# A change to a kernel

A Trainium2 kernel in raw Bass. Each change is traced through the code before it is run; then its result is given, and at the end why.

## The inputs

The reference program's inputs, by name, type and shape:

~~~text
L0_attn_x: float32 [8, 1024, 256]
L0_attn_phase: float32 [4, 256]
L0_attn_Wq: float32 [256, 1024]
L0_attn_bq: float32 [1024]
L0_attn_Wk: float32 [256, 1024]
L0_attn_bk: float32 [1024]
L0_attn_Wv: float32 [256, 1024]
L0_attn_bv: float32 [1024]
L0_attn_Wo: float32 [1024, 256]
L0_attn_bo: float32 [256]
L0_ffn_router_w: float32 [8, 256]
L0_ffn_router_b: float32 [8]
L0_ffn_temperature: float32 [1]
L0_ffn_wg: float32 [8, 256, 512]
L0_ffn_wp: float32 [8, 256, 512]
L0_ffn_wo: float32 [8, 512, 256]
~~~

## The kernel

This version passes the check below. Parts that the changes do not touch are left out, as marked.

~~~python
from contextlib import ExitStack
import concourse.bass as bass
from concourse import mybir
F32 = mybir.dt.float32
F32R = mybir.dt.float32r
I32 = mybir.dt.int32
ALU = mybir.AluOpType
ACT = mybir.ActivationFunctionType
AX = mybir.AxisListType
NB, S, D, H = 8, 1024, 256, 4
E, F = 8, 512
N = NB * S
NT = N // 128
NQ = NT // 4
NM = 2 * NT + E - 1
NW = NM + NM % 2
ITERS = 3
QE = 4
class Chain:
    def __init__(self, eng, sem):
        self.eng, self.sem, self.n = eng, sem, 0
    def __call__(self, ins):
        self.n += 1
        ins.then_inc(self.sem, 1)
        self.eng.wait_ge(self.sem, self.n)
def program(nc, x, phase, Wq, bq, Wk, bk, Wv, bv, Wo, bo, rw, rb, temp, wg, wp, wo, out):
    ctx = ExitStack()
    def sb(name, shape, dt=F32):
        return ctx.enter_context(nc.sbuf_tensor(name, shape, dt))
    def sem(name):
        return ctx.enter_context(nc.semaphore(name))
    with ctx:
        xf = x.rearrange("b s d -> (b s) d")
        of = out.rearrange("b s d -> (b s) d")
        xn_d = nc.dram_tensor("xn_d", [N, D], F32).ap()
        s_d = nc.dram_tensor("s_d", [N, D], F32).ap()
        u_d = nc.dram_tensor("u_d", [N, H * D], F32).ap()
        y_d = nc.dram_tensor("y_d", [2 * N + NM * 128, D], F32).ap()
        m_d = nc.dram_tensor("m_d", [128, 8192], F32).ap()
        brow_d = nc.dram_tensor("brow_d", [32, 128], F32).ap()
        WM = sb("WM", [128, 24576])
        X = WM[:, 0:NT * D].rearrange("p (n d) -> p n d", d=D)
        M_s = WM[:, 16384:24576].rearrange("p (k n) -> p k n", k=2)
        with nc.sbuf_tensor("OH", [128, 2048 + 16 * NW], F32R) as OH:
            pass
        AUX = sb("AUX", [128, 8192])
# ... lines 47 to 51 left out
        WH = sb("WH", [128, 2, 2048], F32R)
        WL = sb("WL", [128, 2, 2048], F32R)
        BR = sb("BR", [128, D])
        QT = WM[:, 0:16384].rearrange("p (x c n) -> p x c n", x=4, c=2)
        XB = sb("XB", [128, 4, D])
        XH = sb("XH", [128, 2, 512], F32R)
        XL = sb("XL", [128, 2, 512], F32R)
        XTJ = sb("XTJ", [128, 2, 4, 128])
        UN = sb("UN", [128, 3, 512])
        US = sb("US", [128, 3, 4, D])
        TM = sb("TM", [128, 512])
        AB = sb("AB", [128, 2, 512])
        AT = sb("AT", [128, 2, 128])
        AC = sb("AC", [128, 2, 128])
        AH = sb("AH", [128, 16])
        RO = AUX[:, 4496:5008].rearrange("p (a d) -> p a d", a=2)
        RO4 = AUX[:, 0:1024].rearrange("p (a d) -> p a d", d=D)
        XG = AUX[:, 0:512].rearrange("p (a d) -> p a d", a=2)
        XGT = AUX[:, 512:1024].rearrange("p (a k n) -> p a k n", a=2, k=2)
        GR = AUX[:, 1024:1536]
        HS = AUX[:, 1536:2560].rearrange("p (a f) -> p a f", a=2)
        HT = AB[:, :, :].rearrange("p a (c n) -> p a c n", c=4)
        YS = AUX[:, 2560:3072].rearrange("p (a d) -> p a d", a=2)
# ... lines 75 to 108 left out
        GP = sb("GP", [128, 4, 2, NQ])
        ioe_i = UN[:, 0, 128:136].bitcast(I32)
        ioe = sb("ioe", [128, E])
        rwT = big[0][:, 0:64].rearrange("p (k e) -> p k e", k=2)
        rwN, vecN = big[4][0:8, 0:256], big[3][0:32, 0:128]
        rb_b = sb("rb_b", [128, E])
# ... lines 115 to 117 left out
        SS = sb("SS", [128, 2, 16])
        SE = sb("SE", [128, 2, 16])
        SA = sb("SA", [128, 4, 16])
# ... lines 121 to 125 left out
        RT = AB
        RS = TM[:, :].rearrange("p (a n) -> p a n", a=2)
        ps = [ctx.enter_context(nc.psum_tensor(f"ps{i}", [128, 512], F32)) for i in range(8)]
        pXT, pS, pD = ps[3], ps[4:6], ps[7]
        def bank(g):
            q, c = divmod(g, 24)
            if c < 16:
                return ((0, 1, 2, 4, 5) if q <= QE else (0, 1, 2, 6, 7))[c % 5]
            return (c - 15) % 3
# ... lines 135 to 138 left out
        def pM(n):
            return ps[6][:, 256 * (n % 2):256 * (n % 2) + 256] if n < 4 * QE else ps[6 + n % 2][:, 0:256]
        bT, bH, bP, bG = ps[4:8]
        mb = ps[0], ps[1], ps[2], ps[4], ps[5]
        mG, mP, mX, mH, mY = ps[0:2], ps[2:4], ps[4], ps[5], ps[6:8]
        s_wv, s_wo, s_qk, s_vl, s_vt, s_sm = (sem(n) for n in ("s_wv", "s_wo", "s_qk", "s_vl", "s_vt", "s_sm"))
        s_x = [sem(f"s_x{i}") for i in range(NQ)]
# ... lines 146 to 152 left out
        s_var, s_sd, s_xn, s_xv = sem("s_var"), sem("s_sd"), sem("s_xn"), sem("s_xv")
        s_ln, s_rm, s_re, s_r = sem("s_ln"), sem("s_rm"), sem("s_re"), sem("s_r")
        s_rt, s_rtc, s_sc, s_rw0, s_rwl = (sem(n) for n in ("s_rt", "s_rtc", "s_sc", "s_rw0", "s_rwl"))
        s_sv, s_sa, s_sp = sem("s_sv"), sem("s_sa"), sem("s_sp")
# ... lines 157 to 188 left out
        def ro(n):
            return RO[:, n % 2, :] if n < 4 * QE else RO4[:, n % 4, :]
        def cs(q):
            if q < NQ - 1:
                return cY1, cY2, cN, cX
            return [M_s[:, i // 2, 2048 * (i % 2):2048 * (i % 2) + 1024].rearrange("p (i d) -> p i d", d=D)
                    for i in range(4)]
        def blk(ap, q):
            return ap[512 * q:512 * q + 512, :].rearrange("(i p) d -> p i d", p=128)
        def rows(ap, q):
            v = ap[S * (q // 2):S * (q // 2) + S, :].rearrange("(h z i r) d -> z h r i d", h=H, z=2, i=4)
            return v[q % 2]
        def halves(q):
            h = 2 * (q % 2)
            v = xn_d[S * (q // 2):S * (q // 2) + S, :].rearrange("(z p h) d -> p h z d", z=2, h=H)
            return v[:, h:h + 2, :, :]
# ... lines 205 to 207 left out
        def _(e):
# ... lines 209 to 226 left out
            def load_xb(q):
                e.wait_ge(s_x[q], 48)
                e.wait_ge(s_xt, 2 * q)
                for a in range(2):
                    e.dma_start(XB[:, 2 * a:2 * a + 2, :], halves(q)[:, a, :, :]).then_inc(s_xb, 16)
# ... lines 232 to 235 left out
            def write_u(q, c):
                w = 8 * q + c
                j = c // 2
                e.wait_ge(s_ca, 24 * q + 16 + c + 1)
                e.dma_start(u_out[q, j, :, 512 * (c % 2):512 * (c % 2) + 512], UN[:, w % 3, :]).then_inc(s_uw[w % 3], 16)
            def load_u(n):
                w = 8 * (n // 4) + 8
                for i in range(3):
                    e.wait_ge(s_uw[i], 16 * ((w - i + 2) // 3))
                if n >= 3:
                    e.wait_ge(s_mx, n - 2)
                e.dma_start(US[:, n % 3, :, :], u_in[n]).then_inc(s_us[n % 3], 16)
            def store_r(n):
                if n < 4 * QE:
                    e.wait_ge(s_pm, n + 1)
                    e.dma_start(s_d[128 * n:128 * n + 128, :], ro(n)).then_inc(s_rs[n % 2], 16)
            def store_c(q):
                e.wait_ge(s_ro, 4 * (q - QE) + 4)
                for h in range(H):
                    e.dma_start(rows(of, q)[h], cs(q)[3][h:128:4]).then_inc(s_o, 16)
            def load_c(q):
                y1, y2, xn, xx = cs(q)
                e.dma_start(y1, blk(y_d, q)).then_inc(s_cl, 16)
                e.dma_start(y2, blk(y_d[N:2 * N, :], q)).then_inc(s_cl, 16)
                e.dma_start(xn, blk(xn_d, q)).then_inc(s_cl, 16)
                if QE < q < NQ - 1:
                    e.wait_ge(s_o, 64 * (q - QE))
                for h in range(H):
                    e.dma_start(xx[h:128:4], rows(xf, q)[h]).then_inc(s_cl, 16)
            def load_e(k):
                if k:
                    e.wait_ge(s_es, 64 * k)
                e.dma_start(cE1, blk(y_d, k)).then_inc(s_e1, 16)
                e.dma_start(cE2, blk(y_d[N:2 * N, :], k)).then_inc(s_e1, 16)
                e.dma_start(cE3, blk(xn_d, k)).then_inc(s_e1, 16)
            def reload_e(k):
                e.wait_ge(s_eg, k + 1)
                e.dma_start(cE1, blk(s_d, k)).then_inc(s_e2, 16)
                for h in range(H):
                    e.dma_start(cE3[h:128:4], rows(xf, k)[h]).then_inc(s_e2, 16)
            def store_e(k):
                e.wait_ge(s_eo, k + 1)
                for h in range(H):
                    e.dma_start(rows(of, k)[h], cE3[h:128:4]).then_inc(s_es, 16)
            def results(q, q1):
                for n in range(4 * q - 4, 4 * q):
                    if n % 4 == 0:
                        load_u(n + 3)
                    store_r(n)
                    if q == QE == q1 and n % 4 == 1:
                        e.wait_ge(s_s, 4 * QE)
                        for x in range(E):
# ... lines 288 to 292 left out
            def segment(q0, q1):
                for q in range(q0, q1):
# ... lines 295 to 298 left out
                    for c in range(8):
                        write_u(q, c)
                        if q > q0:
                            if c == 3:
                                load_u(4 * q - 1)
                            elif c in (5, 7):
                                store_r(4 * q - 4 + (c - 5) // 2)
                    for i in range(3):
                        if i == 1 and q > q0:
                            store_r(4 * q - 2)
                        load_u(4 * q + i)
# ... lines 310 to 345 left out
        def _(e):
# ... lines 347 to 379 left out
            def marks(n):
                for k in range(2):
                    j = 2 * n + k
                    if j % 4 == 3:
                        continue
                    if j >= 16:
                        e.wait_ge(s_od, j - 15)
                    e.tensor_scalar(rank1h[:, j % 16, :], ior_f, slot_p[:, k, n:n + 1], mark[:, k, n:n + 1],
                                    ALU.is_equal, ALU.mult).then_inc(s_oa, 1)
# ... lines 389 to 391 left out
            for n in range(NT):
                marks(n)
                if n == 20:
                    xtj(2)
                    ch(e.iota(dum_i, [[1, NM]], base=2 * N + 256, channel_multiplier=NM))
                    e.tensor_copy(dum, dum_i).then_inc(s_dum, 1)
                elif n == 54:
                    xtj(3)
            e.wait_ge(s_gi, 1)
            for q in range(NQ):
                e.wait_ge(s_x[q], 48)
            for m in range(NM + 5):
                if m < NM:
                    if m >= 2:
                        e.wait_ge(s_gt, m - 1)
                    e.indirect_dma_start(XG[:, m % 2, :], None, xn_d,
                                         bass.IndirectOffsetOnAxis(gidx[:, m:m + 1], 0)).then_inc(s_g[m % 2], 16)
                if m >= 5:
                    e.wait_ge(s_ye, m - 4)
                    e.indirect_dma_start(y_d, bass.IndirectOffsetOnAxis(toks[:, m - 5:m - 4], 0),
                                         YS[:, (m - 5) % 2, :], None).then_inc(s_y[(m - 5) % 2], 16)
            def total(q):
                if q < QE:
                    e.wait_ge(s_e1, 48 * q + 48)
                    y1, y2, xn = cE1, cE2, cE3
                else:
                    e.wait_ge(s_cl, 112 * (q - QE + 1))
                    y1, y2, xn, _ = cs(q)
                for i in range(4):
                    for k, y in enumerate((y1, y2)):
                        ins = e.tensor_tensor(y[:, i, :], y[:, i, :], GP[:, i, k, q, None].broadcast_to([128, D]),
                                              ALU.mult)
                ch(ins)
                for i in range(4):
                    ins = e.tensor_tensor(y1[:, i, :], y1[:, i, :], y2[:, i, :], ALU.add)
                ch(ins)
                for i in range(4):
                    ins = e.tensor_tensor(y1[:, i, :], y1[:, i, :], xn[:, i, :], ALU.add)
                ins.then_inc(s_et if q < QE else s_ct, 1)
            def result(n):
                r, i = ro(n), n % 4
                _, y2, _, xx = cs(n // 4)
                e.wait_ge(s_pm, n + 1)
                e.wait_ge(s_cg, n // 4 - QE + 1)
                ch(e.tensor_tensor(r, r, y2[:, i, :], ALU.mult))
                e.tensor_tensor(xx[:, i, :], r, xx[:, i, :], ALU.add).then_inc(s_ro, 1)
            def finish(q):
                for n in range(4 * q, 4 * q + 4):
                    result(n)
            e.wait_ge(s_gp, 2)
            for q in range(QE, NQ + 1):
                if q < NQ:
                    xtj(q)
                if q > QE:
                    total(q - 1)
                if q in host:
                    total(host[q])
                if q > QE:
                    finish(q - 1)
        @block.scalar
        def _(e):
            ch = Chain(e, s_ac)
            e.dma_start(rwN, rw).then_inc(s_vl, 16)
            e.dma_start(vecN[0:8, :], phase.rearrange("h (c p) -> (h c) p", p=128)).then_inc(s_vl, 16)
            for i, v in enumerate((bq, bk, bv)):
                e.dma_start(vecN[8 * i + 8:8 * i + 16, :], v.rearrange("(c p) -> c p", p=128)).then_inc(s_vl, 16)
            e.dma_start(rb_b[:, :], rb.partition_broadcast(128)).then_inc(s_sm, 16)
            e.dma_start(tmp_b[:, 0:1], temp.partition_broadcast(128)).then_inc(s_sm, 16)
            e.dma_start(bo_b[:, :], bo.partition_broadcast(128)).then_inc(s_sm, 16)
            def deviation(g):
                e.wait_ge(s_var, g + 1)
                v = tA[:, 8 * g:8 * g + 8]
                e.activation(v, v, ACT.Sqrt, bias=eps[:, 0:1]).then_inc(s_sd, 1)
            def routed(i):
                e.wait_ge(s_rt, i + 1)
                if i >= 2:
                    e.wait_ge(s_rm, i - 1)
                e.activation(RT[:, i % 2, 0:512], (bT, bH)[i % 2][:, :], ACT.Copy).then_inc(s_rtc, 1)
            e.wait_ge(s_const, 3)
            deviation(0)
            for i in range(NT // 2):
                g = i // 4
                if i % 4 == 0:
                    e.wait_ge(s_ln, g + 1)
                elif i % 4 == 2 and g < 7:
                    deviation(g + 1)
                for n in (2 * i, 2 * i + 1)[:2 - i % 2]:
                    e.activation(X[:, n, :], X[:, n, :], ACT.Identity, bias=nmr[:, n:n + 1],
                                 scale=rstd[:, n:n + 1]).then_inc(s_xn, 1)
                if i:
                    routed(i - 1)
            routed(NT // 2 - 1)
            e.wait_ge(s_sinv, 1)
            e.activation(trig[:, 1, :], php[:, 1, :], ACT.Sin)
            e.activation(trig[:, 0, :], php[:, 2, :], ACT.Sin).then_inc(s_sina, 1)
            def xt(q, k):
                e.wait_ge(s_xt, 2 * q + k + 1)
                if q:
                    e.wait_ge(s_ch, 24 * q - 8)
                    e.wait_ge(s_xtj, 2 * q)
                e.activation(XH[:, k, :], pXT[:, :], ACT.Copy).then_inc(s_xtc, 1)
            xt(0, 0)
            for k in range(4):
                e.wait_ge(s_wvt, k + 1)
                e.activation(WvT[:, 2 * k:2 * k + 2, :].rearrange("p c n -> p (c n)"), ps[k % 3][:, :],
                             ACT.Copy).then_inc(s_wvtc, 1)
            sc, t, ex = big[0], big[1], big[2]
            side = {}
            def sink(it, k):
                o, i, f = ((ex, t, ACT.Exp), (sm[2], sm[1], ACT.Ln),
                           (ex, t, ACT.Exp), (sm[2], bP[:, 128:192], ACT.Ln))[k]
                if k == 3:
                    e.wait_ge(s_sp, 3 * it + 3)
                else:
                    e.wait_ge(s_sv, 6 * it + (1, 2, 5)[k])
                e.activation(o, i, f).then_inc(s_sa, 1)
            def sink_end():
                e.wait_ge(s_sv, 6 * ITERS + 1)
                e.activation(ex, sc, ACT.Exp).then_inc(s_sa, 1)
            fold = {0: (0, 1), 3: (0, 2), 6: (0, 3), 8: (1, 0), 10: (1, 1), 14: (1, 2), 16: (1, 3)}
            for c, a in {1: (2, 0), 3: (2, 1), 12: (2, 2), 17: (2, 3)}.items():
                side[c] = lambda a=a: sink(*a)
            side[18] = sink_end
            sink(0, 0)
            xt(0, 1)
            for j in range(18):
                e.wait_ge(s_m, j + 1)
                if j < 16:
                    k, g, jp = j // 8, j // 2 % 4, j % 2
                    if j == 8:
                        e.wait_ge(s_wsp, 4)
                    e.activation(M_s[:, k, :].rearrange("p (j g o) -> p j g o", j=4, g=4)[:, 2 * jp:2 * jp + 2, g, :],
                                 mb[j % 5][:, :].rearrange("p (j o) -> p j o", j=2), ACT.Copy).then_inc(s_mc, 1)
                else:
                    jp = j - 16
                    e.activation(c4[:, 512 * jp:512 * jp + 512], mb[j % 5][0:4, :], ACT.Copy).then_inc(s_mc, 1)
                if j in fold:
                    sink(*fold[j])
            def silu(q):
                if q < QE:
                    e.wait_ge(s_et, q + 1)
                    e.activation(cE2, cE1, ACT.Silu).then_inc(s_eg, 1)
                else:
                    e.wait_ge(s_ct, q - QE + 1)
                    y1, y2, _, _ = cs(q)
                    e.activation(y2, y1, ACT.Silu).then_inc(s_cg, 1)
            def segment(q0, q1):
                if q0 == 0:
                    for q in range(NQ):
                        e.wait_ge(s_x[q], 48)
                for q in range(q0, q1):
                    for c in range(24):
                        e.wait_ge(s_ch, 24 * q + c + 1)
                        b = ps[bank(24 * q + c)][:, :]
                        if c < 16:
                            x, i = c // 8, c % 8
                            e.activation(QT[:, 2 * x, i % 2, :].rearrange("p (t h) -> p t h", h=H)[:, :, i // 2], b,
                                         ACT.Identity, bias=bcs[:, x, 0, i:i + 1],
                                         scale=trig[:, 0, i:i + 1]).then_inc(s_ca, 1)
                        else:
                            w = 8 * q + c - 16
                            if w >= 3:
                                e.wait_ge(s_uw[w % 3], 16 * (w // 3))
                            e.activation(UN[:, w % 3, :], b, ACT.Copy).then_inc(s_ca, 1)
                        if 24 * q + c in side:
                            side[24 * q + c]()
                        if q > QE and c == 18:
                            silu(q - 1)
                        if q + 1 < q1 and c in (17, 20):
                            xt(q + 1, c // 20)
                    for i in range(4):
                        n = 4 * q + i
                        e.wait_ge(s_sub, n + 1)
                        e.activation(SE[:, n % 2, :], SS[:, n % 2, :], ACT.Exp, scale=1.0 / 16).then_inc(s_exp, 1)
                        if i == 1 and q in host:
                            silu(host[q])
                if q1 == NQ:
                    silu(NQ - 1)
            e.wait_ge(s_trig, 1)
            segment(0, QE)
            def gt(m):
                e.wait_ge(s_gt, m + 1)
                if m >= 2:
                    e.wait_ge(s_u, m - 1)
                e.activation(XGT[:, m % 2, :, :].rearrange("p k n -> p (k n)"), mX[:, 0:256],
                             ACT.Copy).then_inc(s_gtc, 1)
            def relu(m):
                e.wait_ge(s_u, m + 1)
                if m >= 1:
                    e.wait_ge(s_h, m)
                e.activation(GR[:, :], mG[m % 2][:, :], ACT.Relu).then_inc(s_gr, 1)
            def ht(m):
                e.wait_ge(s_ht, m + 1)
                if m >= 2:
                    e.wait_ge(s_dn, m - 1)
                e.activation(HT[:, m % 2, :, :].rearrange("p c n -> p (c n)"), mH[:, :], ACT.Copy).then_inc(s_htc, 1)
            def ye(m):
                e.wait_ge(s_dn, m + 1)
                if m >= 2:
                    e.wait_ge(s_y[m % 2], 16 * (m // 2))
                e.activation(YS[:, m % 2, :], mY[m % 2][:, 0:256], ACT.Copy).then_inc(s_ye, 1)
            gt(0)
            for m in range(NM + 2):
                if m < NM:
                    relu(m)
                if m + 1 < NM:
                    gt(m + 1)
                if 1 <= m <= NM:
                    ht(m - 1)
                if m >= NM:
                    xt(QE, m - NM)
                if m >= 2:
                    ye(m - 2)
            segment(QE, NQ)
        @block.tensor
        def _(e):
            e.wait_ge(s_const, 1)
            e.wait_ge(s_vl, 80)
            e.transpose(bP[:, 0:32], vecN, ident[0:32, 0:32])
            for k in range(2):
                mm = e.transpose(bP[:, 32 + 8 * k:40 + 8 * k], rwN[:, 128 * k:128 * k + 128], ident[0:8, 0:8])
            mm.then_inc(s_vt, 1)
            def turned():
                e.wait_ge(s_wv, 16)
                for i in range(4):
                    if i >= 3:
                        e.wait_ge(s_wvtc, i - 2)
                    for c in range(2):
                        for k in range(2):
                            col = 128 * (2 * i + c)
                            mm = e.transpose(ps[i % 3][:, 256 * c + 128 * k:256 * c + 128 * k + 128],
                                             Wv_s[:, k, col:col + 128], ident[:, :])
                    mm.then_inc(s_wvt, 1)
            def rt(i):
                if i >= 2:
                    e.wait_ge(s_rtc, i - 1)
                e.wait_ge(s_xn, 2 * i + 2 - (i + 1) // 2)
                if i % 2:
                    e.wait_ge(s_xv, (i + 1) // 2)
                for n in range(2):
                    for k in range(2):
                        mm = e.transpose((bT, bH)[i % 2][:, 256 * k + 128 * n:256 * k + 128 * n + 128],
                                         X[:, 2 * i + n, 128 * k:128 * k + 128], ident[:, :])
                mm.then_inc(s_rt, 1)
            def rmm(i):
                e.wait_ge(s_rtc, i + 1)
                g, a = i // 4, 32 * (i % 4)
                if a == 0 and g >= 3:
                    e.wait_ge(s_re, g - 2)
                for k in range(2):
                    mm = e.matmul(ps[g % 3][a:a + 32, 0:256], rwT[:, k, :], RT[:, i % 2, 256 * k:256 * k + 256],
                                  start=(k == 0), stop=(k == 1))
                mm.then_inc(s_rm, 1)
            def back(g):
                e.wait_ge(s_re, g + 1)
                if g >= 2:
                    e.wait_ge(s_sc, g - 1)
                for n in range(2):
                    mm = e.transpose((bP, bG)[g % 2][:, 128 * n:128 * n + 128], RS[:, g % 2, 128 * n:128 * n + 128], ident[:, :])
                mm.then_inc(s_r, 1)
            for i in range(NT // 2 + 1):
                if i < NT // 2:
                    rt(i)
                if i == 1:
                    e.wait_ge(s_rwl, 2)
                if i >= 1:
                    rmm(i - 1)
                if i >= 6 and i % 4 == 2:
                    back(i // 4 - 1)
            back(7)
            e.wait_ge(s_const, 3)
            side = {}
            def sink(it, k):
                e.wait_ge(s_sv, 6 * it + (3, 4, 6)[k])
                if k == 0:
                    mm = e.transpose(bP[0:64, 0:128], sm[3], ident[:, :])
                elif k == 1:
                    mm = e.matmul(bP[:, 256:320], ones[0:64, :], sm[5][0:64, :], start=True, stop=True)
                else:
                    mm = e.matmul(bP[:, 128:192], ones[:, :], sm[6], start=True, stop=True)
                mm.then_inc(s_sp, 1)
            def sink_end():
                e.wait_ge(s_sv, 6 * ITERS + 2)
                e.matmul(bG[:, :], upper, big[5], start=True, stop=True)
                e.matmul(bP[:, :], ones[:, :], big[5], start=True, stop=True).then_inc(s_sp, 1)
            fold = {3: (0, 0), 4: (0, 1), 7: (0, 2), 13: (1, 0), 14: (1, 1), 17: (1, 2)}
            for c, a in {9: (2, 0), 12: (2, 1), 17: (2, 2)}.items():
                side[c] = lambda a=a: sink(*a)
            side[24 + 1] = sink_end
            def xt(q, k):
                n = 2 * q + k
                if q and k == 0:
                    e.wait_ge(s_xb, 32 * q)
                if n:
                    e.wait_ge(s_xtd, n)
                src = XB if q else X
                for i in range(4):
                    mm = e.transpose(pXT[:, 128 * i:128 * i + 128], src[:, i, 128 * k:128 * k + 128], ident[:, :])
                mm.then_inc(s_xt, 1)
            xt(0, 0)
            turned()
            xt(0, 1)
            e.wait_ge(s_wvtc, 4)
            e.wait_ge(s_wo, 32)
            for j in range(18):
                if j >= 5:
                    e.wait_ge(s_mc, j - 4)
                jp = j % 2
                wo_r = Wo_s[jp].rearrange("p (j c) o -> p c j o", c=2)
                for c in range(2):
                    if j < 16:
                        k, g = j // 8, j // 2 % 4
                        mm = e.matmul(mb[j % 5][:, :], WvT[:, 2 * g + c, 128 * k:128 * k + 128], wo_r[:, c, :, :],
                                      start=(c == 0), stop=(c == 1))
                    else:
                        mm = e.matmul(mb[j % 5][0:4, :], bvT[:, c:8:2], wo_r[:, c, :, :],
                                      start=(c == 0), stop=(c == 1))
                mm.then_inc(s_m, 1)
                if j in fold:
                    sink(*fold[j])
            def ring(n):
                o = prior[n]
                if o is not None:
                    e.wait_ge(s_ca, o + 1)
                    e.wait_ge(s_cd, 16 * (o // 24) + min(o % 24 + 1, 16))
                if bank(n) >= 6:
                    e.wait_ge(s_pm, 4 * (n // 24) - 4)
                elif bank(n) >= 4 and n >= 24:
                    e.wait_ge(s_sm1, 4 * (n // 24))
                return ps[bank(n)]
            def scores(n):
                if n >= 2:
                    e.wait_ge(s_sm1, n - 1)
                for c in range(4):
                    col = 128 * (4 * (n % 4) + c)
                    for x in range(2):
                        for h in range(2):
                            mm = e.matmul(pS[n % 2][:, 128 * c:128 * c + 128], QT[:, x, h, col:col + 128],
                                          QT[:, 2 + x, h, col:col + 128], start=(x == h == 0), stop=(x == h == 1))
                mm.then_inc(s_s, 1)
            def mix(n):
                e.wait_ge(s_atc, n + 1)
                e.wait_ge(s_ub, n + 1)
                if n == 0:
                    e.wait_ge(s_disp, 1)
                else:
                    e.wait_ge(s_pm, n if n <= 4 * QE else n - 1)
                for c in range(4):
                    mm = e.matmul(pM(n)[32 * c:32 * c + 32, :],
                                  AT[:, n % 2, 32 * c:32 * c + 32], US[:, n % 3, c, :], start=True, stop=True)
                mm.then_inc(s_mx, 1)
            def place(js):
                for j in js:
                    e.wait_ge(s_oa, 3 * (j // 4) + min(j % 4, 2) + 1)
                    e.wait_ge(s_ob, 2 * (j // 4) + (2 if j % 4 == 3 else 1))
                    e.matmul(pD[:, 0:NW], rank1h[:, j % 16, :], tile1h[:, j % 16, :],
                             start=(j == 0), stop=(j == 2 * NT - 1)).then_inc(s_od, 1)
            def weigh():
                e.wait_ge(s_sel, 1)
                gv = gate.rearrange("p k (b h z) -> p k b h z", b=NB, h=H)
                for i in range(4):
                    for h in range(H):
                        mm = e.matmul(pD[:, 32 * i:32 * i + 32], seli[:, h, i, :], gv[:, :, :, h, :],
                                      start=(h == 0), stop=(h == 3))
                mm.then_inc(s_gp, 1)
            def segment(q0, q1):
                for q in range(q0, q1):
                    e.wait_ge(s_xtc, 2 * q + 2)
                    e.wait_ge(s_xtd, 2 * q + 2)
                    for c in range(24):
                        b = ring(24 * q + c)
                        if c < 16:
                            for k in range(2):
                                for w, xx in ((WH, XH), (WH, XL), (WL, XH)):
                                    mm = e.matmul(b[:, :], w[:, k, 128 * c:128 * c + 128], xx[:, k, :],
                                                  start=(k == 0 and w is WH and xx is XH), stop=(k == 1 and w is WL))
                        else:
                            if c == 16:
# ... lines 770 to 772 left out
                            a = c - 16
                            if q == QE and a % 2 == 0:
                                e.wait_ge(s_ml[a // 2], 16)
                            for k in range(2):
# ... lines 777 to 781 left out
                        place(lists.get((q, c), ()))
                        if q > q0 and c in (18, 20, 22, 23):
                            if c == 18:
                                e.wait_ge(s_ca, 24 * q + 16)
                                e.wait_ge(s_cd, 16 * q + 16)
                            mix(4 * q - 4 + (18, 20, 22, 23).index(c))
                        if q + 1 < q1 and c in (17, 20):
                            xt(q + 1, c // 20)
                    e.wait_ge(s_ca, 24 * q + 16)
# ... lines 791 to 802 left out
            def gt(m):
                e.wait_ge(s_g[m % 2], 16 * (m // 2 + 1))
                if m >= 1:
                    e.wait_ge(s_gtc, m)
                for k in range(2):
                    mm = e.transpose(mX[:, 128 * k:128 * k + 128], XG[:, m % 2, 128 * k:128 * k + 128], ident[:, :])
                mm.then_inc(s_gt, 1)
            regs = [e.alloc_register(f"eo{i}") for i in range(4)]
            def up(m):
                e.reg_load(regs[m % 4], eoff[0:1, m:m + 1])
                off[m] = e.snap(regs[m % 4], min_val=0, max_val=7 * 1024)
                e.wait_ge(s_gtc, m + 1)
                if m >= 2:
                    e.wait_ge(s_h, m - 1)
                for b, base in ((mG[m % 2], 0), (mP[m % 2], 16384)):
                    for k in range(2):
                        mm = e.matmul(b[:, :], XGT[:, m % 2, k, :], WM[:, bass.ds(off[m] + (base + 512 * k), 512)],
                                      start=(k == 0), stop=(k == 1))
                mm.then_inc(s_u, 1)
            def ht(m):
                e.wait_ge(s_h, m + 1)
                if m >= 1:
                    e.wait_ge(s_htc, m)
                for c in range(4):
                    mm = e.transpose(mH[:, 128 * c:128 * c + 128], HS[:, m % 2, 128 * c:128 * c + 128], ident[:, :])
                mm.then_inc(s_ht, 1)
            def down(m):
                if m == 0:
                    e.wait_ge(s_wol, 16 * E)
                e.wait_ge(s_htc, m + 1)
                if m >= 2:
                    e.wait_ge(s_ye, m - 1)
                for c in range(4):
                    mm = e.matmul(mY[m % 2][:, 0:256], HT[:, m % 2, c, :],
                                  WM[:, bass.ds(off[m] + (8192 + 256 * c), 256)], start=(c == 0), stop=(c == 3))
                mm.then_inc(s_dn, 1)
            e.wait_ge(s_wgl, 32 * E)
            e.wait_ge(s_eoff, 1)
            e.wait_ge(s_gi, 1)
            e.wait_ge(s_pm, 4 * QE)
            e.wait_ge(s_ca, 24 * QE)
            gt(0)
            for m in range(NM + 2):
                if m < NM:
                    up(m)
                if m + 1 < NM:
                    gt(m + 1)
                if 1 <= m <= NM:
                    ht(m - 1)
                if m >= NM:
                    xt(QE, m - NM)
                if m >= 2:
                    down(m - 2)
            e.wait_ge(s_h, NM)
            segment(QE, NQ)
        @block.vector
        def _(e):
            ch = Chain(e, s_vc)
            TWO_PI_HI, TWO_PI_LO = 6.28125, 0.0019353071795864769
            MAGIC = 12582912.0
            PI = 3.1415925
            t0, r, t2 = php[:, 0, :], php[:, 1, :], php[:, 2, :]
            def angles():
                ch(e.tensor_scalar(t0, pht, 0.15915494309189535, None, ALU.mult))
                ch(e.tensor_scalar(t0, t0, MAGIC, None, ALU.add))
                ch(e.tensor_scalar(t0, t0, -MAGIC, None, ALU.add))
                ch(e.scalar_tensor_tensor(r, t0, -TWO_PI_HI, pht, ALU.mult, ALU.add))
                ch(e.scalar_tensor_tensor(r, t0, -TWO_PI_LO, r, ALU.mult, ALU.add))
                ch(e.tensor_scalar(r, r, -PI, PI, ALU.max, ALU.min))
                ch(e.scalar_tensor_tensor(t2, r, -1.0, r, ALU.mult, ALU.max))
                e.tensor_scalar(t2, t2, -1.0, 1.5707963267948966, ALU.mult, ALU.add).then_inc(s_sinv, 1)
            def rotations():
                e.wait_ge(s_sina, 1)
                for a in range(2):
                    for b in range(2):
                        ins = e.tensor_tensor(bcs[:, a, b, :], bqk[:, a, :], trig[:, b, :], ALU.mult)
                ins.then_inc(s_trig, 1)
            e.wait_ge(s_const, 1)
            e.tensor_reduce(maskt[:, :], ident[:, :].rearrange("p (t h) -> p t h", h=H), AX.X, ALU.add)
            ch(e.tensor_reduce(maskr[:, :], ident[:, :].rearrange("p (r a) -> p r a", a=16), AX.X, ALU.add))
            ch(e.tensor_reduce(mask8[:, :], maskt[:, :].rearrange("p (a t) -> p t a", t=8), AX.X, ALU.add))
            def stats(q):
                e.wait_ge(s_x[q], 16)
                for i in range(4):
                    ins = e.bn_stats(st[:, 4 * q + i, :], X[:, 4 * q + i, :])
                return ins
            def moments(g):
                o = slice(8 * g, 8 * g + 8)
                e.tensor_tensor(mean[:, o], st[:, o, 1], st[:, o, 4], ALU.add)
                ch(e.tensor_tensor(rstd[:, o], st[:, o, 1], st[:, o, 4], ALU.subtract))
                e.tensor_tensor(tA[:, o], st[:, o, 2], st[:, o, 5], ALU.add)
                e.tensor_scalar(mean[:, o], mean[:, o], 0.5, None, ALU.mult)
                ch(e.scalar_tensor_tensor(rstd[:, o], rstd[:, o], 0.25, rstd[:, o], ALU.mult, ALU.mult))
                e.scalar_tensor_tensor(tA[:, o], tA[:, o], 1.0 / D, rstd[:, o], ALU.mult, ALU.add).then_inc(s_var, 1)
            def scales(g):
                o = slice(8 * g, 8 * g + 8)
                e.wait_ge(s_sd, g + 1)
                ch(e.reciprocal(rstd[:, o], tA[:, o]))
                e.scalar_tensor_tensor(nmr[:, o], mean[:, o], -1.0, rstd[:, o], ALU.mult, ALU.mult).then_inc(s_ln, 1)
            def routed(g):
                e.wait_ge(s_rm, 4 * g + 4)
                if g >= 2:
                    e.wait_ge(s_r, g - 1)
                e.tensor_copy(RS[:, g % 2, :], ps[g % 3][:, 0:256]).then_inc(s_re, 1)
            def scored(g):
                e.wait_ge(s_r, g + 1)
                e.tensor_tensor(SC[:, 64 * g:64 * g + 64].rearrange("p (a n e) -> p n a e", a=4, n=2),
                                (bP, bG)[g % 2][:, 0:256].rearrange("p (n a e) -> p n a e", n=2, a=4)[:, :, :, 0:E],
                                rb_b[:, None, None, :].broadcast_to([128, 2, 4, E]), ALU.add).then_inc(s_sc, 1)
            def split(i):
                w, k = i // 2, i % 2
                cols = slice(1024 * w, 1024 * w + 1024)
                e.wait_ge(s_qk, 64)
                ch(e.tensor_copy(WH[:, k, cols], Wst[w][k]))
                e.tensor_tensor(WL[:, k, cols], Wst[w][k], WH[:, k, cols].bitcast(F32), ALU.subtract).then_inc(s_wsp, 1)
            sc, t, ex, oh1, oh2, sel, tT, cum, one, pos = big[0:10]
            SC = big[1]
            m64, s64, l64, cm, cmx, dg, cs = sm[0:7]
            def ne(a):
                return a.rearrange("p (n e) -> p n e", e=E)
            def bie(a):
                return a.rearrange("p (b i e) -> p b i e", b=NB, i=8)
            def over_e(a):
                return a[:, :, None].broadcast_to([128, NT, E])
            def over_n(a):
                return a[:, None, :].broadcast_to([128, NT, E])
            def over_i(a):
                return a.rearrange("p (b e) -> p b e", e=E)[:, :, None, :].broadcast_to([128, NB, 8, E])
            side = {}
            e.wait_ge(s_io, 1)
            ch(e.tensor_copy(iom[:, :], iom_i[:, 0:NM]))
            ch(e.tensor_copy(ioe[:, :], ioe_i))
            ch(e.tensor_copy(iom_f, iom_i[:, :]))
            ch(e.tensor_copy(ior_f, ior_i[:, :]))
            ch(e.memset(one, 1.0))
            ch(e.tensor_scalar(mark.bitcast(I32), mark.bitcast(I32), 16, None, ALU.logical_shift_left))
            e.wait_ge(s_vt, 1)
            e.wait_ge(s_rw0, 1)
            e.tensor_copy(vec[:, :, :].rearrange("p a c -> p (a c)"), bP[:, 0:32]).then_inc(s_rwl, 1)
            e.tensor_copy(rwT[:, :, 0:E], bP[:, 32:48].rearrange("p (k e) -> p k e", k=2)).then_inc(s_rwl, 1)
            for g in range(8):
                stats(2 * g)
                if g >= 3:
                    scored(g - 3)
                if g >= 2:
                    routed(g - 2)
                ch(stats(2 * g + 1))
                moments(g)
                scales(g)
                for n in (8 * g + 3, 8 * g + 7):
                    e.wait_ge(s_ln, g + 1)
                    e.tensor_scalar(X[:, n, :], X[:, n, :], rstd[:, n:n + 1], nmr[:, n:n + 1],
                                    ALU.mult, ALU.add).then_inc(s_xv, 1)
                if g == 2:
                    e.wait_ge(s_sm, 16 * 3)
                    ch(e.tensor_scalar(tmp_b[:, 0:1], tmp_b[:, 0:1], 0.1, None, ALU.max))
                    ch(e.reciprocal(tmp_b[:, 1:2], tmp_b[:, 0:1]))
            angles()
            scored(5)
            routed(6)
            scored(6)
            routed(7)
            scored(7)
            e.wait_ge(s_sc, 8)
            ch(e.tensor_scalar(sc, SC, tmp_b[:, 1:2], None, ALU.mult))
            def sink(it, k):
                if k == 0:
                    ch(e.tensor_reduce(m64, ne(sc), AX.X, ALU.max))
                    e.tensor_tensor(ne(t), ne(sc), over_e(m64), ALU.subtract).then_inc(s_sv, 1)
                elif k == 1:
                    e.wait_ge(s_sa, 4 * it + 1)
                    e.tensor_reduce(s64, ne(ex), AX.X, ALU.add).then_inc(s_sv, 1)
                elif k == 2:
                    e.wait_ge(s_sa, 4 * it + 2)
                    ch(e.tensor_tensor(ne(sc), ne(t), over_e(l64), ALU.subtract))
                    e.tensor_reduce(cm, sc.rearrange("p (b i e) -> p b e i", b=NB, i=8), AX.X,
                                    ALU.max).then_inc(s_sv, 1)
                elif k == 3:
                    e.wait_ge(s_sp, 3 * it + 1)
                    ch(e.tensor_reduce(cmx[0:64, 0:1], bP[0:64, 0:128], AX.X, ALU.max))
                    e.tensor_scalar(dg[0:64, :], ident[0:64, 0:64], cmx[0:64, 0:1], None, ALU.mult).then_inc(s_sv, 1)
                elif k == 4:
                    e.wait_ge(s_sp, 3 * it + 2)
                    e.tensor_tensor(bie(t), bie(sc), over_i(bP[:, 256:320]), ALU.subtract).then_inc(s_sv, 1)
                elif k == 5:
                    e.wait_ge(s_sa, 4 * it + 3)
                    e.tensor_reduce(cs, ex.rearrange("p (b i e) -> p b e i", b=NB, i=8), AX.X,
                                    ALU.add).then_inc(s_sv, 1)
                else:
                    e.wait_ge(s_sa, 4 * it + 4)
                    ins = e.tensor_tensor(bie(sc), bie(t), over_i(l64), ALU.subtract)
                    if it + 1 < ITERS:
                        ch(ins)
                        sink(it + 1, 0)
                    else:
                        ins.then_inc(s_sv, 1)
            for c, a in {2: (2, 1), 4: (2, 2), 8: (2, 3), 11: (2, 4), 13: (2, 5), 17: (2, 6)}.items():
                side[c] = lambda a=a: sink(*a)
            v1, v2, f1, den, rec = sm[7:12]
            def top(g, v, f, oh):
                ch(e.tensor_reduce(v, ne(g), AX.X, ALU.max))
                ch(e.tensor_tensor(ne(t), ne(g), over_e(v), ALU.is_equal))
                ch(e.tensor_tensor(ne(t), ne(t), over_n(ioe[:, :]), ALU.mult))
                ch(e.tensor_reduce(f, ne(t), AX.X, ALU.max))
                ch(e.tensor_tensor(ne(oh), over_n(ioe[:, :]), over_e(f), ALU.is_equal))
            def gates():
                e.wait_ge(s_sa, 4 * ITERS + 1)
                ch(e.tensor_reduce(s64, ne(ex), AX.X, ALU.add))
                ch(e.tensor_scalar(s64, s64, 1e-8, None, ALU.add))
                ch(e.reciprocal(m64, s64))
                ch(e.tensor_tensor(ne(ex), ne(ex), over_e(m64), ALU.mult))
            def top1():
                top(ex, v1, f1, oh1)
                ch(e.scalar_tensor_tensor(sc, oh1, -4.0, ex, ALU.mult, ALU.add))
            def top2():
                top(sc, v2, f1, oh2)
                e.tensor_tensor(sel, oh1, oh2, ALU.add).then_inc(s_sv, 1)
                ch(e.tensor_tensor(den, v1, v2, ALU.add))
                ch(e.tensor_scalar(den, den, 1e-8, None, ALU.add))
                ch(e.reciprocal(rec, den))
                e.tensor_tensor(gate[:, 0, :], v1, rec, ALU.mult)
                e.tensor_tensor(gate[:, 1, :], v2, rec, ALU.mult)
            def ranks():
                e.wait_ge(s_sp, 3 * ITERS + 1)
                ch(e.tensor_copy(tT.rearrange("p (e n) -> p e n", e=E), bP[:, :].rearrange("p (n e) -> p e n", e=E)))
                ch(e.tensor_tensor_scan(cum, one, tT, 0.0, ALU.mult, ALU.add))
                ch(e.tensor_tensor(t, cum, tT, ALU.subtract))
                c8 = cum.rearrange("p (e n) -> p e n", e=E)[:, :, NT - 1]
                e8 = t.rearrange("p (e n) -> p e n", e=E)[:, :, 0]
                cnt, ntf, tend, tst, off = (sm[12][:, 8 * i:8 * i + 8] for i in range(5))
                ch(e.tensor_tensor(cnt, c8, e8, ALU.subtract))
                ch(e.tensor_scalar(i8[:, 0, :], cnt, 127.0, None, ALU.add))
                ch(e.tensor_scalar(i8[:, 1, :], i8[:, 0, :], 7, None, ALU.arith_shift_right))
                ch(e.tensor_copy(ntf, i8[:, 1, :]))
                ch(e.tensor_tensor_scan(tend, one[:, 0:8], ntf, 0.0, ALU.mult, ALU.add))
                ch(e.tensor_tensor(tst, tend, ntf, ALU.subtract))
                ch(e.scalar_tensor_tensor(off, tst, 128.0, e8, ALU.mult, ALU.subtract))
                ch(e.tensor_tensor(ne(pos), ne(bG[:, :]), t.rearrange("p (e n) -> p n e", e=E), ALU.add))
                ch(e.tensor_tensor(ne(pos), ne(pos), over_n(off), ALU.add))
            def slotted(k, oh):
                p = sm[13].bitcast(I32)
# ... lines 1044 to 1055 left out
            def experts():
                tend = sm[12][:, 16:24]
                em3 = em.rearrange("p (m e) -> p m e", e=7)
                ch(e.tensor_tensor(em3, iom[:, :, None].broadcast_to([128, NM, 7]),
                                   tend[:, None, 0:7].broadcast_to([128, NM, 7]), ALU.is_ge))
                ch(e.tensor_reduce(iom[:, :], em3, AX.X, ALU.add))
                e.tensor_scalar(eoff[:, 0:NM], iom[:, :], 1024.0, None, ALU.mult).then_inc(s_eoff, 1)
# ... lines 1063 to 1069 left out
            def xt(q, k):
                e.wait_ge(s_xtc, 2 * q + k + 1)
                e.tensor_tensor(XL[:, k, :], pXT[:, :], XH[:, k, :].bitcast(F32), ALU.subtract).then_inc(s_xtd, 1)
# ... lines 1073 to 1087 left out
            def g4(a, n):
                return a[:, n % 2, :].rearrange("p (c g) -> p c g", g=H)
            diag = maskt[:, None, :, None].broadcast_to([128, 4, 32, H])
            def soft_a(n):
                e.wait_ge(s_s, n + 1)
                e.tensor_tensor(TM[:, :].rearrange("p (c t g) -> p c t g", c=4, g=H),
                                pS[n % 2][:, :].rearrange("p (c t g) -> p c t g", c=4, g=H), diag,
                                ALU.mult).then_inc(s_sm1, 1)
                e.wait_ge(s_sm1, n + 1)
                ch(e.tensor_reduce(g4(SS, n), TM[:, :].rearrange("p (c t g) -> p c g t", c=4, g=H), AX.X, ALU.add))
                ch(e.tensor_reduce(sx[:, 0, :], g4(SS, n), AX.X, ALU.max))
                e.tensor_tensor(g4(SS, n), g4(SS, n), sx[:, 0, :, None].broadcast_to([128, 4, 4]),
                                ALU.subtract).then_inc(s_sub, 1)
            def soft_b(n):
                e.wait_ge(s_exp, n + 1)
                ch(e.tensor_reduce(sx[:, 1, :], g4(SE, n), AX.X, ALU.add))
                ch(e.reciprocal(sx[:, 2, :], sx[:, 1, :]))
                e.tensor_tensor(SA[:, n % 4, :].rearrange("p (c g) -> p c g", g=H), g4(SE, n),
                                sx[:, 2, :, None].broadcast_to([128, 4, 4]), ALU.mult).then_inc(s_sa2, 1)
# ... lines 1107 to 1122 left out
            def biased(n):
                if n == 0:
                    e.wait_ge(s_b3, 16 * 8)
                e.wait_ge(s_us[n % 3], 16 * (n // 3 + 1))
                u = US[:, n % 3, :, :]
                e.tensor_tensor(u, u, BR[:, None, :].broadcast_to([128, 4, D]), ALU.add).then_inc(s_ub, 1)
            def mixed(n):
                e.wait_ge(s_mx, n + 1)
                if 2 <= n < 4 * QE:
                    e.wait_ge(s_rs[n % 2], 16 * (n // 2))
                if n >= 4 * QE + 4:
                    e.wait_ge(s_ro, n - 4 * QE - 3)
                e.tensor_tensor(ro(n), pM(n), bo_b[:, :], ALU.add).then_inc(s_pm, 1)
            def early(k):
                e.wait_ge(s_e2, 80 * k + 80)
                ch(e.tensor_tensor(cE1, cE1, cE2, ALU.mult))
                e.tensor_tensor(cE3, cE1, cE3, ALU.add).then_inc(s_eo, 1)
            def marks(gs):
                e.wait_ge(s_disp, 1)
                for g in gs:
                        if g >= 4:
                            e.wait_ge(s_od, 4 * g - 12)
                        e.tensor_tensor(tile1h[:, 4 * (g % 4):4 * (g % 4) + 4, :].rearrange("p (n k) m -> p n k m", k=2),
                                        iom_f[:, None, None, :].broadcast_to([128, 2, 2, NW]),
                                        slot_m[:, :, 2 * g:2 * g + 2].rearrange("p k n -> p n k")[:, :, :, None]
                                        .broadcast_to([128, 2, 2, NW]), ALU.is_equal).then_inc(s_ob, 1)
                        e.tensor_scalar(rank1h[:, (4 * g + 3) % 16, :], ior_f, slot_p[:, 1, 2 * g + 1:2 * g + 2],
                                        mark[:, 1, 2 * g + 1:2 * g + 2], ALU.is_equal, ALU.mult).then_inc(s_ob, 1)
# ... lines 1151 to 1171 left out
            def segment(q0, q1):
# ... lines 1173 to 1178 left out
                for q in range(q0, q1):
                    for c in range(24):
                        if c < 16:
                            e.wait_ge(s_ca, 24 * q + c + 1)
                            x, i = c // 8, c % 8
                            e.tensor_scalar(QT[:, 2 * x + 1, i % 2, :].rearrange("p (t h) -> p t h", h=H)[:, :, i // 2],
                                            ps[bank(24 * q + c)][:, :], bqk[:, x, i:i + 1], trig[:, 1, i:i + 1],
                                            ALU.add, ALU.mult).then_inc(s_cd, 1)
                        if 24 * q + c in side:
# ... lines 1188 to 1195 left out
                        if (q, c) in firsts:
                            marks(firsts[q, c])
                        if q - 1 in host and c == 8:
                            early(host[q - 1])
                        if q + 1 < q1 and c in (17, 20):
                            xt(q + 1, c // 20)
                    if q == QE - 1:
# ... lines 1203 to 1230 left out
_INS = ['L0_attn_x', 'L0_attn_phase', 'L0_attn_Wq', 'L0_attn_bq', 'L0_attn_Wk', 'L0_attn_bk', 'L0_attn_Wv',
        'L0_attn_bv', 'L0_attn_Wo', 'L0_attn_bo', 'L0_ffn_router_w', 'L0_ffn_router_b', 'L0_ffn_temperature',
        'L0_ffn_wg', 'L0_ffn_wp', 'L0_ffn_wo']
def kernel(**inputs):
# ... lines 1235 to 1240 left out
    for name in _INS:
        a = _np.ascontiguousarray(inputs[name])
        arrays[f"in_{name}_dram"] = a
        args.append(nc.dram_tensor(f"in_{name}_dram", a.shape, _mybir.dt.from_np(a.dtype), kind="ExternalInput").ap())
    o = nc.dram_tensor("out_0_dram", (NB, S, D), _mybir.dt.float32, kind="ExternalOutput").ap()
# ... lines 1246 to 1249 left out
~~~

## The check

Each version is built for the chip and then run in the instruction-level simulator with its race detector on. The run must end, and the outputs must be finite and agree with the reference within bounds. A version can fail by a data race, a semaphore race, a deadlock, NaN or inf, wrong values, a read of memory that it has not written, or a refusal by the build. The simulator fills memory that was never written with NaN and refuses most reads of bytes that still belong to an earlier tile.

## Change 1, to the kernel above

~~~diff
--- before.py
+++ after.py
@@ -636,10 +636,10 @@
             def rmm(i):
                 e.wait_ge(s_rtc, i + 1)
                 g, a = i // 4, 32 * (i % 4)
-                if a == 0 and g >= 3:
-                    e.wait_ge(s_re, g - 2)
+                if a == 0 and g >= 4:
+                    e.wait_ge(s_re, g - 3)
                 for k in range(2):
-                    mm = e.matmul(ps[g % 3][a:a + 32, 0:256], rwT[:, k, :], RT[:, i % 2, 256 * k:256 * k + 256],
+                    mm = e.matmul(ps[g % 4][a:a + 32, 0:256], rwT[:, k, :], RT[:, i % 2, 256 * k:256 * k + 256],
                                   start=(k == 0), stop=(k == 1))
                 mm.then_inc(s_rm, 1)
             def back(g):
@@ -903,7 +903,7 @@
                 e.wait_ge(s_rm, 4 * g + 4)
                 if g >= 2:
                     e.wait_ge(s_r, g - 1)
-                e.tensor_copy(RS[:, g % 2, :], ps[g % 3][:, 0:256]).then_inc(s_re, 1)
+                e.tensor_copy(RS[:, g % 2, :], ps[g % 4][:, 0:256]).then_inc(s_re, 1)
             def scored(g):
                 e.wait_ge(s_r, g + 1)
                 e.tensor_tensor(SC[:, 64 * g:64 * g + 64].rearrange("p (a n e) -> p n a e", a=4, n=2),
@@ -942,10 +942,6 @@
             e.tensor_copy(rwT[:, :, 0:E], bP[:, 32:48].rearrange("p (k e) -> p k e", k=2)).then_inc(s_rwl, 1)
             for g in range(8):
                 stats(2 * g)
-                if g >= 3:
-                    scored(g - 3)
-                if g >= 2:
-                    routed(g - 2)
                 ch(stats(2 * g + 1))
                 moments(g)
                 scales(g)
@@ -957,7 +953,13 @@
                     e.wait_ge(s_sm, 16 * 3)
                     ch(e.tensor_scalar(tmp_b[:, 0:1], tmp_b[:, 0:1], 0.1, None, ALU.max))
                     ch(e.reciprocal(tmp_b[:, 1:2], tmp_b[:, 0:1]))
+                if g >= 4:
+                    scored(g - 4)
+                if g >= 3:
+                    routed(g - 3)
             angles()
+            scored(4)
+            routed(5)
             scored(5)
             routed(6)
             scored(6)
~~~

### Trace

1. The diff, hunk by hunk.
 - Hunk 1, tensor `rmm(i)`: the output rotates over `ps[g % 4]` instead of `ps[g % 3]`, so ps[3] is new. The reuse wait becomes `s_re >= g - 3` from g = 4.
 - Hunk 2, vector `routed(g)`: reads `ps[g % 4][:, 0:256]` into `RS[:, g % 2, :]` and increments `s_re`.
 - Hunk 3, vector loop over g: removes `scored(g - 3)` and `routed(g - 2)` from between `stats(2 * g)` and `stats(2 * g + 1)`.
 - Hunk 4: adds `scored(g - 4)` for g >= 4 and `routed(g - 3)` for g >= 3 at the end of the body. After `angles()` it adds `scored(4)` and `routed(5)`.

2. Hunks 1 and 2, bank agreement. Writer and reader both use g % 4: g = 0 gives ps[0], g = 3 gives ps[3], g = 4 gives ps[0], g = 7 gives ps[3]. Reuse at g = 4 waits `s_re >= 1` (copy of group 0), and at g = 7 waits `s_re >= 4` (copy of group 3). Each is the copy of the bank's previous user, and the wait stands at a == 0, before the group's first matmul. Within a group, the four values of a select four different 32-partition quadrants, and the copy waits `s_rm >= 4g + 4`, after all four. This closes.

3. Is ps[3] free during routing? `pXT` is `ps[3]`, `bT, bH, bP, bG` are ps[4] to ps[7], and the early transposes go to bP. The first pXT write is `xt(0, 0)` on the tensor queue, after `back(7)`, which waits `s_re >= 8`. The last routing copy of ps[3], group 7, is the eighth increment of `s_re`. `turned()` writes ps[0] to ps[2] after the same wait. No collision on ps[3] shows in the printed lines.

4. Hunks 3 and 4, coverage. `routed(0)` to `routed(4)` run at g = 3 to 7, then `routed(5)`, `routed(6)` and `routed(7)` after the loop. `scored(0)` to `scored(3)` run at g = 4 to 7, then 4, 5, 6 and 7. Every group appears once, in order. `routed(g)` for g >= 2 waits `s_r >= g - 1`, the transpose that last read its RS half. For g = 2, at vector trip 5, this needs back(0). The slot rule holds, but `routed` now stands behind a trip's `scales`, which raises a question of progress.

5. Question: who needs `s_re` early, and can the vector engine get there? On the tensor queue, `for i in range(NT // 2 + 1)` runs `rt(i)`, `rmm(i - 1)`, then `if i >= 6 and i % 4 == 2: back(i // 4 - 1)`. NT is 64, so i runs from 0 to 32. At i = 6 the order is rt(6), rmm(5), back(0). `back(0)` begins with `e.wait_ge(s_re, g + 1)`, that is s_re >= 1. rt(7) is issued only after that wait, in trip 7.

6. The supplier is `routed(0)`, the first instruction sequence to increment `s_re`. In the new code it runs at vector g = 3, after `stats(6)`, `stats(7)`, `moments(3)`, `scales(3)` and the two X normalisations. `scales(3)` begins with `e.wait_ge(s_sd, g + 1)`, that is s_sd >= 4.

7. The supplier of `s_sd` is the scalar engine's `deviation(g)`, one increment each. `deviation(0)` runs before the loop; then `elif i % 4 == 2 and g < 7: deviation(g + 1)` gives deviation(1) at i = 2, deviation(2) at i = 6 and deviation(3) at i = 10. So s_sd reaches 4 only once the scalar loop reaches i = 10. Before that come the `routed(i - 1)` calls of trips 1 to 9, that is scalar routed(0) to routed(8).

8. The scalar engine traced by hand. `routed(i)` waits `s_rt >= i + 1` and, for i >= 2, `s_rm >= i - 1`.
 - Trip 2: deviation(1) after s_var >= 2, then X tiles 4 and 5, then routed(1), needing s_rt >= 2. Fine.
 - Trip 4: `s_ln >= 2`, supplied by scales(1) after s_sd >= 2. Fine.
 - Trip 6: deviation(2) needs s_var >= 3, supplied by vector trip 2, which no longer waits on routing. routed(5) needs s_rt >= 6 and s_rm >= 4. Available.
 - Trip 7: routed(6) needs s_rt >= 7, from rt(6), and s_rm >= 5. rt(6) needs `s_xn >= 2*6 + 2 - 3 = 11`; trips 0 to 6 give 2+1+2+1+2+1+2 = 11. Available.
 - Trip 8: `s_ln >= 3` comes from scales(2) with s_sd = 3. Then X tiles 16 and 17, then routed(7), needing s_rt >= 8.

9. s_rt >= 8 is given by rt(7), in tensor trip 7. The tensor queue stands in trip 6 at back(0), waiting s_re >= 1. The waits on each queue are taken in program order, so rt(7) cannot be issued past that wait. The tensor engine pulls only weight loads ahead, and by the Trainium skill's tensor engine page matmuls keep program order, so no rt(7) increment can slip by.

10. The cycle is closed: tensor back(0) waits for vector routed(0); vector routed(0) stands behind scales(3), waiting s_sd >= 4; scalar deviation(3) stands at trip 10, behind routed(7) in trip 8, waiting s_rt >= 8; tensor rt(7) stands behind back(0). At the stop s_re = 0, s_sd = 3, s_rt = 7.

11. Cross-check against the code before the change, to test that the reading is not too strict. There `routed(0)` stood in vector trip 2 after `stats(4)` and before `moments(2)`. It needed only s_rm >= 4 and, earlier, scales(1) with s_sd >= 2, which scalar trip 2 supplies. s_rm >= 4 comes from rmm(3) at tensor trip 4, before back(0). back(0) at i = 6 therefore passed. The model gives progress there and a stop only with the later position, so the counts agree with a passing baseline.

12. Could the vector increments of s_re or the scalar increments of s_sd come from another place? In the printed lines `s_re` is incremented only by vector `routed` and `s_sd` only by `deviation`. Neither the tensor condition nor the scalar position of `deviation` is edited by the diff. The omitted lines do not alter the printed order of these three loops.

13. Remaining places. `scored(g - 4)` before `routed(g - 3)` waits s_r >= g - 3, whose back never completes. At `back(2)` the wait `s_sc >= 1` would likewise depend on a later trip. No memory fault precedes the stop: groups 0 and 1 write ps[0] and ps[1], and ps[3] is not written before it.

14. Weighing. Bank rotation and the slot waits hold. The moved `routed(0)` sits one `scales` too late for the unchanged `back(0)` at tensor trip 6, and the stop is certain on every schedule, since it rests on program order and counts alone. The forecast is a deadlock during the routing phase, before any output is written.

Verdict before the run: it deadlocks (chance of passing: 3 in 100).

### Result

The version deadlocked.

~~~text
DeadlockException: Deadlock detected!
simulate(): machine quiescent with 21 timeline(s) still parked — deadlock:
  core 0 I-1095: parked on SemWait { wait: SyncWait { sync_type: semaphore, id: 166, ant_name: Some("s_xtd"), wait_mode: sem_ge_imm, wait_value: Some(2), wait_reg: None }, receive_overhead_ns: 8 }
  core 0 I-21084: parked on SemWait { wait: SyncWait { sync_type: semaphore, id: 138, ant_name: Some("s_sd"), wait_mode: sem_ge_imm, wait_value: Some(4), wait_reg: None }, receive_overhead_ns: 7 }
  core 0 I-3068: parked on SemWait { wait: SyncWait { sync_type: semaphore, id: 145, ant_name: Some("s_rt"), wait_mode: sem_ge_imm, wait_value: Some(8), wait_reg: None }, receive_overhead_ns: 4 }
[cut]
~~~

## Trying a fix

Steps 5 to 10 found this fault: I-21084, parked on s_sd >= 4, is vector scales(3); I-3068, on s_rt >= 8, is scalar routed(7). Tensor back(0) must follow rt(8), so each back call moves four trips later. The message is cut.

~~~diff
--- before.py
+++ after.py
@@ -657,6 +657,7 @@
                 if i >= 1:
                     rmm(i - 1)
-                if i >= 6 and i % 4 == 2:
-                    back(i // 4 - 1)
+                if i >= 10 and i % 4 == 2:
+                    back(i // 4 - 2)
+            back(6)
             back(7)
             e.wait_ge(s_const, 3)
~~~

At tensor trip 4k+2, back(k-2) waits for vector routed(k-2), which follows scales(k+1) and scalar deviation(k+1) at trip 4k+2. Scalar reaches that with s_rt >= 4k+1, already supplied. back(0) to back(5) run in the loop, then back(6) and back(7), so all eight counts of s_r remain. RS, bP and bG keep their reuse waits, and xt(0, 0) still follows s_re >= 8. The remaining risk is a dependence in left-out lines. Chance of passing: 92 in 100.

The patched version passed the check.

The pass confirms that later `back` calls open the cycle; it was not run on a chip. Two wordings are false: "each back call moves four trips later", since `back(6)` moves from trip 30 to just after the loop and `back(7)` stays; and the forecast's `scales(k+1)`, which fits only k = 2 to 6. The patch cures the fault, giving up the earlier `back` transposes. By count, earlier `deviation` calls would also serve (not run).

## Why change 1 failed

The rule comes from the code: each queue takes its waits in order, so a producer may not stand behind work that needs its own consumer to finish. Before the change `routed(0)` stood behind no `scales` later than `scales(1)`, fed by `deviation(1)` at i = 2, and its `s_rm >= 4` came from `rmm(3)` at tensor trip 4. A chip would hang too: the Trainium skill's hang page lists unsatisfiable semaphore waits.

The trace in hindsight. The forecast was right, with the right cause. Steps 5 to 10 decided it and hold when recounted: `s_xn` for `rt(6)` is 11, and the stop is at s_sd = 3 and s_rt = 7.

Step 12 leaned on left-out lines for the sole sources of `s_re` and `s_sd`; the runs fit it. Step 13's "likewise" is false for `s_sc >= 1`: `scored(0)` stands behind `scales(4)` and `deviation(4)` at scalar trip 14, which needs only s_rt >= 13, so with `back(0)` and `back(1)` past, that wait at tensor trip 14 would be met. It is the other wait of `back(2)`, s_re >= 3, that would repeat the cycle there: `routed(2)` stands behind `scales(5)` and `deviation(5)` at scalar trip 18, which needs s_rt >= 17. The bank rotation of steps 2 and 3 stands unchanged in the patched version.

To carry over. When a producer is moved later on one in-order queue, walk its consumer's fixed trip number on the other queues and check that every wait now ahead of the producer can be met by work issued before that consumer.
